# A change to a kernel

A Trainium2 kernel in raw Bass for eight cores. Each change is traced through the code before it is run; then its result is given, and at the end why.

## The inputs

From the reference program:

~~~python
kernel_name = 'mk_seq_preln_d1_jaxref_2048_46e308'
~~~

The reference program's inputs, by name, type and shape, before any split over the cores:

~~~text
L0_attn_x: float32 [4, 4096, 2048]
L0_attn_Wq: float32 [2048, 2048]
L0_attn_Wk: float32 [2048, 2048]
L0_attn_Wv: float32 [2048, 2048]
L0_attn_Wo: float32 [2048, 2048]
L0_attn_norm_w: float32 [2048]
L0_ffn_gate_w: float32 [8, 2048]
L0_ffn_w1: float32 [8, 1024, 2048]
L0_ffn_w2: float32 [8, 2048, 1024]
L0_ffn_w3: float32 [8, 1024, 2048]
L0_ffn_ws1: float32 [1024, 2048]
L0_ffn_ws2: float32 [2048, 1024]
L0_ffn_ws3: float32 [1024, 2048]
~~~

## The kernel

This version passes the check below. Parts that the changes do not touch are left out, as marked.

~~~python
from collections import deque
import numpy as np
import concourse.bass as bass
import concourse.mybir as mybir
from concourse.bass_utils import run_bass_kernel_spmd
from concourse.alu_op_type import AluOpType as OP
F32 = mybir.dt.float32
BF16 = mybir.dt.bfloat16
I32 = mybir.dt.int32
U32 = mybir.dt.uint32
AF = mybir.ActivationFunctionType
AX = mybir.AxisListType
D = 2048
H = 16
TOK = 2048
PRE = 384
CAP = 640
NX = 8
SLOTS = NX * CAP
EPS_LN = 1e-5
EPS_RMS = 4e-6
FAR = 65536.0
SMALL = 2.0 ** -32
BACK = 2.0 ** 64
SB0 = 16512
BLOCKS = [(8, 8, [(0, 512), (512, 512)])]
BLOCKS += [(e, CAP // 128, [(0, 256), (256, CAP - 256)]) for e in range(NX)]
BLOCKS += [(8, 8, [(0, 512), (512, 512)])]
NB = len(BLOCKS)
NARROW = 128
HN = {}
YN = {}
# ... lines 33 to 42 left out
NRING = 17
NACC = 10
ABUF = [0, 1, 2, 3, 4, 0, 1, 2] + [3, 4, 0, 1, 2, 5] + [3, 4, 0, 1, 2, 5] + [6, 7, 8, 9]
AUSE = [ABUF[:_a].count(ABUF[_a]) for _a in range(24)]
MIXES = ((), (0,), (1, 2), (3,), (4, 5), (6,), (7, 8), (9,))
QH = [(0, 0), (1, 0), (0, 1), (1, 1), (0, 2), (1, 2), (2, 0), (2, 1), (2, 2), (3, 0), (3, 1), (3, 2),
# ... lines 49 to 51 left out
NG = len(QH)
SLOT = {qh: g for g, qh in enumerate(QH)}
NT = [4 if q else 3 for q, h in QH]
NS = [4 if q in (1, 2, 3) else 3 for q, h in QH]
ON, PH, TC = [], [], []
# ... lines 57 to 65 left out
VAT = {1: [(0, 1, 0), (0, 1, 1)], 2: [(1, 0, 0), (1, 0, 1)], 3: [(1, 1, 0), (1, 1, 1)],
# ... lines 67 to 73 left out
VU = [(0, 0, 0), (0, 0, 1)] + [u for g in sorted(VAT) for u in VAT[g]]
VN = {u: i for i, u in enumerate(VU)}
VSLOT = {u: g for g in VAT for u in VAT[g]}
NV = len(VU)
WVUSE = ((1, 3, 5, 7), (0, 2, 4, 6))
WVBUF = {j: b for b in range(2) for j in WVUSE[b]}
NX1 = 19
NSTG = 7
LN_AT = {0: (7,), 1: (8,), 2: (9,), 3: (10,), 4: (11, 12), 5: (13,), 6: (14,), 7: (15,), 8: (16,), 9: (17, 18)}
WBUF = [h if h < 3 else (h - 3) % 2 for h in range(H)]
WUSE = [1 if h < 3 else (h - 3) // 2 + 2 for h in range(H)]
WPREV = [h - 3 if h < 5 else h - 2 for h in range(H)]
CPY = {}
for _j in range(24):
    CPY[8, _j] = len(CPY)
NSH = len(CPY)
# ... lines 90 to 92 left out
NCP = len(CPY)
COPY0 = 14
COPIES = [("wo", i) for i in range(16)] + sorted(CPY, key=CPY.get)
COPY_AT = {g: [] for g in range(NG)}
for _i, _c in enumerate(COPIES):
    COPY_AT[COPY0 + _i * (SLOT[2, 15] - COPY0) // len(COPIES)].append(_c)
LATE = ((1, 2), (3, 4), (6,))
def t_count(g, n):
    return TC[g] + n + 1
def own(g):
    return ON[g]
def v_first(g):
    units = VAT.get(g, ())
    alone = len(units) == 1 and g + 1 < NG and QH[g + 1][0] == 0
    return () if alone else units[0:1]
def v_second(g):
    units = VAT.get(g, ())
    return units[len(v_first(g)):]
def ln_index(q, i):
    return i if q == 0 else 3 + (q - 1) * 4 + i
def ln_tile(L):
    return (0, L) if L < 3 else (1 + (L - 3) // 4, (L - 3) % 4)
class Kernel:
    def __init__(self):
        nc = self.nc = bass.Bass("TRN2", target_bir_lowering=False)
        din = lambda n, s: nc.dram_tensor(n, s, F32, kind="ExternalInput").ap()
# ... lines 119 to 129 left out
        self.out = nc.dram_tensor("out", [TOK, D], F32, kind="ExternalOutput").ap()
        dint = lambda n, s, dt: nc.dram_tensor(n, s, dt, kind="Internal").ap()
# ... lines 132 to 134 left out
        self.eo = dint("eo", [SLOTS, D], BF16)
# ... lines 136 to 166 left out
        self.T = at("T", [128, 3, 128], F32, o + 18048)
# ... lines 168 to 209 left out
        gg = [at("gg%d" % i, [128, D], BF16, p)
              for i, p in enumerate((16384, 36864, 57344, 114688, 118784, 61440))]
        self.gg = [gg[0:2], gg[2:4], gg[4:6]]
# ... lines 213 to 216 left out
        self.wr = [at("wr%d" % i, [128, D], BF16, p) for i, p in enumerate(ring)]
# ... lines 218 to 223 left out
        self.ps = nc.alloc_psum_tensor("ps", [128, 8, 512], F32)
# ... lines 225 to 227 left out
        sem = nc.alloc_semaphore
# ... lines 229 to 245 left out
        self.d_gg = [sem("d_gg%d" % i) for i in range(3)]
        self.d_wr = [sem("d_wr%d" % i) for i in range(NRING)]
        self.p_iota = sem("p_iota")
        self.v_cst = sem("v_cst")
        self.v_tmp = sem("v_tmp")
# ... lines 251 to 298 left out
        self.t_h = sem("t_h")
        self.t_u3 = sem("t_u3")
        self.t_y = sem("t_y")
        self.t_xg = sem("t_xg")
# ... lines 303 to 309 left out
        self.v_cmb = sem("v_cmb")
        self.v_mix = sem("v_mix")
        self.f_go = sem("f_go")
        self.f_x = sem("f_x")
# ... lines 314 to 321 left out
        self.f_st = sem("f_st")
        self.banks = deque([(0, None), (1, None), (2, None)])
        self.bank = {}
    def part(self, t, off, dims):
        b = t[:, :]
        return bass.AP(tensor=b.tensor, offset=b.offset + off, ap=[list(b.ap[0])] + dims)
    def halves(self, t, off, step, nt):
        return self.part(t, off, [[65, nt], [step, 2], [1, 64]])
    def groups(self, t, off, nt):
        return self.part(t, off, [[520, 2], [65, nt], [1, 64]])
    def tiles(self, t, nt):
        return self.part(t, 0, [[128, nt], [64, 2], [1, 64]])
    def pbf(self, b):
        return self.ps[:, b, :].bitcast(BF16)
    def take(self, t, key, freed):
        b, cond = self.banks.popleft()
        if cond:
            t.wait_ge(cond[0], cond[1])
        self.banks.append((b, freed))
        self.bank[key] = b
        return b
    def pe_ln(self, t, L):
        q, i = ln_tile(L)
        t.wait_ge(self.v_xn1, L + 1)
        for hf in range(2):
            b = self.take(t, ("ln", L, hf), (self.a_ln, 2 * L + hf + 1))
            for k in range(8):
                ins = t.transpose(self.pbf(b)[:, k * 128:(k + 1) * 128],
                                  self.xp[L % NSTG][:, (8 * hf + k) * 128:(8 * hf + k + 1) * 128],
                                  self.iden[:, :])
            ins.then_inc(self.t_ln, 1)
    def x_of(self, q):
        return self.xT[q - 1] if q else self.xpT
    def pe_k(self, t, g):
        q, h = QH[g]
        w = 512 if q else PRE
        t.wait_ge(self.d_wk[WBUF[h]], 16 * WUSE[h])
        t.wait_ge(self.a_ln, 2 * (ln_index(q, 3 if q else 2) + 1))
        b = self.take(t, ("k", g), (self.a_th1, g + 1))
        for k in range(16):
            ins = t.matmul(self.ps[:, b, 0:w], self.wk[WBUF[h]][:, k * 128:(k + 1) * 128],
                           self.x_of(q)[:, k, 0:w], start=(k == 0), stop=(k == 15))
        ins.then_inc(self.t_k, 1)
    def pe_q(self, t, g, half):
        q, h = QH[g]
        if half == 0:
            t.wait_ge(self.d_wq[WBUF[h]], 16 * WUSE[h])
            self.take(t, ("q", g), (self.v_qt, own(g)))
        b = self.bank["q", g]
        for k in range(8 * half, 8 * half + 8):
            ins = t.matmul(self.ps[:, b, :], self.wq[WBUF[h]][:, k * 128:(k + 1) * 128],
                           self.x_of(q)[:, k, :], start=(k == 0), stop=(k == 15))
        if half:
            ins.then_inc(self.t_q, 1)
# ... lines 376 to 390 left out
    def v_tile(self, g, i):
        q, h = QH[g]
        r = 4 * q - 1 + i if q else i
        return self.v[h // 2 % 2][:, r, (h % 2) * 128:(h % 2 + 1) * 128]
    def pe_wo(self, t, n, dg, f0=0, f1=16):
        if f0 == 0:
            t.wait_ge(self.a_sq, own(SLOT[n // 4 + 1, 15]))
            self.take(t, ("wo", n, dg), (self.v_y1, 4 * n + dg + 1))
        b = self.bank["wo", n, dg]
        for f in range(f0, f1):
            if n == 0 and f % 4 == 0:
                t.wait_ge(self.d_wo[f // 4], 64)
            ins = t.matmul(self.ps[:, b, :], self.ob[:, f, n * 128:(n + 1) * 128],
                           self.wo[f // 4][:, f % 4, dg * 512:(dg + 1) * 512], start=(f == 0), stop=(f == 15))
        if f1 == 16:
            ins.then_inc(self.t_wo, 1)
    def x2_of(self, n):
        return self.s0x[n // 4][:, n % 4, :] if n < 8 else self.x2T[:, :]
    def pe_x2(self, t, n, take):
        t.wait_ge(self.v_xn2, n + 1)
        for hf in range(2):
            b = take(t, ("x2", n, hf), (self.a_x2, 2 * n + hf + 1))
            for k in range(8):
                ins = t.transpose(self.pbf(b)[:, k * 128:(k + 1) * 128],
                                  self.xn2[n % 3][:, (8 * hf + k) * 128:(8 * hf + k + 1) * 128],
                                  self.iden[:, :])
            ins.then_inc(self.t_x2, 1)
    def pe_gate(self, t, n, take):
        t.wait_ge(self.a_x2, 2 * n + 2)
        b = take(t, ("gate", n), (self.v_lg, n + 1))
        for k in range(16):
            ins = t.matmul(self.ps[:, b, 0:8], self.x2_of(n)[:, k * 128:(k + 1) * 128],
                           self.gw[:, k * 8:(k + 1) * 8], start=(k == 0), stop=(k == 15))
        ins.then_inc(self.t_gate, 1)
    def pe_rank(self, t, n, take):
        t.wait_ge(self.v_sel, n + 1)
        b = take(t, ("rank", n), (self.v_cnt, n + 1))
        t.matmul(self.ps[:, b, 0:8], self.tri[:, :], self.sel[:, :], start=True, stop=True)
        t.matmul(self.ps[:, b, 8:16], self.ones[:, :], self.sel[:, :],
                 start=True, stop=True).then_inc(self.t_rank, 1)
    def pe_left(self, t, step, take):
        if step == 1:
            self.pe_gate(t, 14, take)
        elif step == 2:
            self.pe_x2(t, 15, take)
        elif step == 3:
            self.pe_rank(t, 14, take)
            self.pe_gate(t, 15, take)
        elif step == 6:
            self.pe_rank(t, 15, take)
    def pe_ss(self, t, g):
        q, h = QH[g]
        t.wait_ge(self.a_sq, own(g))
        if own(g) == 64:
            t.wait_ge(self.a_rc, 1)
        for i in range(4):
            c = 4 * (q - 1) + i
            ins = t.matmul(self.ps[:, 7, c:c + 1], self.sq[:, i * 128:(i + 1) * 128], self.ones[:, 0:1],
                           start=(own(g) == 1 and i == 0), stop=(h == 15), skip_group_check=True)
        ins.then_inc(self.t_ss, 1)
    def pe_kt(self, t, g):
        t.wait_ge(self.v_kd, g + 1)
        if g:
            t.wait_ge(self.a_kT, g)
        for i in range(NS[g]):
            ins = t.transpose(self.pbf(4)[:, i * 128:(i + 1) * 128],
                              self.kd[:, i * 128:(i + 1) * 128], self.iden[:, :])
        ins.then_inc(self.t_kT, 1)
    def pe_sc(self, t, g):
        t.wait_ge(self.v_qt, own(g))
        if own(g) > 1:
            t.wait_ge(self.v_mask, own(g) - 1)
        for i in range(4):
            c = i * 128
            ins = t.matmul(self.ps[:, 3, c:c + 128], self.kd[:, c:c + 128],
                           self.qt[own(g) % 2][:, c:c + 128], start=True, stop=True)
        ins.then_inc(self.t_sc, 1)
    def pe_u(self, t, g):
        q, h = QH[g]
        t.wait_ge(self.a_kT, g + 1)
        t.wait_ge(self.a_v, VN[h // 2, q, 1] + 1)
        if g:
            t.wait_ge(self.v_T, TC[g])
        for i in range(NS[g]):
            ins = t.matmul(self.ps[:, 5, i * 128:(i + 1) * 128], self.kT[:, i * 128:(i + 1) * 128],
                           self.v_tile(g, i), start=True, stop=True)
        ins.then_inc(self.t_u, 1)
    def pe_o(self, t, g):
        t.wait_ge(self.v_mask, own(g))
        t.wait_ge(self.a_sp, 4 * own(g))
        if own(g) > 1:
            t.wait_ge(self.a_sq, own(g) - 1)
        for i in range(4):
            c = i * 128
            t.matmul(self.ps[:, 6, c:c + 128], self.v_tile(g, i), self.scb[:, c:c + 128],
                     start=True, stop=False)
            ins = t.matmul(self.ps[:, 6, c:c + 128], self.Sp[:, c:c + 128],
                           self.qt[own(g) % 2][:, c:c + 128], start=False, stop=True)
        ins.then_inc(self.t_o, 1)
    def pe_program(self, t):
# ... lines 491 to 557 left out
    def pe_xg(self, t, e):
        for j in range(5):
            n = 5 * e + j
            t.wait_ge(self.d_xst[j], 16 * (e + 1))
            for hf in range(2):
                b = self.take(t, ("xg", n, hf), (self.v_xg if hf else self.a_xg, n + 1))
                for k in range(8):
                    ins = t.transpose(self.pbf(b)[:, k * 128:(k + 1) * 128],
                                      self.xst[j][:, (8 * hf + k) * 128:(8 * hf + k + 1) * 128],
                                      self.iden[:, :])
            ins.then_inc(self.t_xg, 1)
    def pe_ffn(self, t):
        self.banks.appendleft((7, (self.a_rc, 2)))
        for b in range(NB):
            self.pe_hidden(t, b, BLOCKS[b][2])
            if b == 0:
# ... lines 574 to 582 left out
            self.pe_down(t, b)
            if 0 < b < NB - 1:
                banks = deque(self.banks)
                with t.If(count[b - 1] > 512):
                    self.pe_fifth(t, b, True)
                self.banks = banks
                with t.Else():
                    self.pe_fifth(t, b, False)
    def pe_hidden(self, t, b, splits):
        if 0 < b < NB - 1:
            t.wait_ge(self.a_xg, 5 * b)
            t.wait_ge(self.v_xg, 5 * b)
        for ic in range(8):
            for wh in range(2):
                c = 24 * b + 2 * ic + wh
                t.wait_ge(self.d_wr[c % NRING], 16 * (c // NRING + 1))
                for s, (off, w) in enumerate(splits):
                    n = HN[b, ic, s]
                    if b == 0 and ic == 0 and wh == 0:
                        t.wait_ge(self.a_x2, 8 * (s + 1))
                    if b == NB - 1 and ic == 0 and wh == 0:
                        t.wait_ge(self.d_s3x[s], 64)
                    bk = self.take(t, (wh, b, ic, s), (self.v_g, n) if wh else (self.a_sil, n))
                    if s and 0 < b < NB - 1:
                        self.pe_tail(t, b, c, wh, bk)
                        continue
                    for k in range(16):
                        if b == 0:
                            rhs = self.s0x[s][:, :, k * 128:(k + 1) * 128]
                        elif b < NB - 1:
                            rhs = self.xg[(b - 1) % 2][:, k, off:off + w]
                        else:
                            rhs = self.s3x[s][:, :, k * 128:(k + 1) * 128]
                        ins = t.matmul(self.ps[:, bk, 0:w], self.wr[c % NRING][:, k * 128:(k + 1) * 128], rhs,
                                       start=(k == 0), stop=(k == 15))
                    ins.then_inc(self.t_u3 if wh else self.t_h, 1)
            if b == 0 and ic < 3:
                for step in LATE[ic]:
                    self.pe_left(t, step, self.take)
    def pe_tail(self, t, b, c, wh, bk):
        cols = self.cols[b - 1]
        for k in range(16):
            ins = t.matmul(self.ps[:, bk, 0:CAP - 256].shape_from_register(cols),
                           self.wr[c % NRING][:, k * 128:(k + 1) * 128],
                           self.xg[(b - 1) % 2][:, k, 256:CAP].shape_from_register(cols),
                           start=(k == 0), stop=(k == 15))
        ins.then_inc(self.t_u3 if wh else self.t_h, 1)
    def pe_down(self, t, b):
        nt, splits = BLOCKS[b][1], BLOCKS[b][2]
        t.wait_ge(self.v_g, HN[b, 7, len(splits) - 1])
        for ic in range(8):
            c = 24 * b + 16 + ic
            t.wait_ge(self.d_wr[c % NRING], 16 * (c // NRING + 1))
        for tt in range(4 if nt == 5 else nt):
            for dg in range(4):
                self.pe_y(t, b, tt, dg)
    def pe_y(self, t, b, tt, dg):
        n = YN[b, tt, dg]
        if b == 0:
            freed = (self.v_z, n)
        elif b < NB - 1:
            m = (b - 1) * 10 + tt * 2 + dg // 2 + 1
            freed = (self.v_eo, m) if dg % 2 else (self.a_eo, m)
        else:
            freed = (self.v_cmb, n - YN[NB - 2, CAP // 128 - 1, 3])
        bk = self.take(t, ("y", b, tt, dg), freed)
        for ic in range(8):
            c = 24 * b + 16 + ic
            if 0 < b < NB - 1:
                lhs = self.gb[:, ic, tt * 128:(tt + 1) * 128]
            else:
                lhs = (self.g3 if b else self.g0)[tt // 4][:, ic, (tt % 4) * 128:(tt % 4 + 1) * 128]
            ins = t.matmul(self.ps[:, bk, :], lhs, self.wr[c % NRING][:, dg * 512:(dg + 1) * 512],
                           start=(ic == 0), stop=(ic == 7))
        ins.then_inc(self.t_y, 1)
    def pe_fifth(self, t, b, some):
        for dg in range(4):
            if some:
                self.pe_y(t, b, 4, dg)
                continue
            m = (b - 1) * 10 + 8 + dg // 2 + 1
            bk = self.take(t, ("y", b, 4, dg), (self.v_eo, m) if dg % 2 else (self.a_eo, m))
            c = 24 * b + 16
            t.matmul(self.ps[:, bk, 0:8], self.gb[:, 0, 0:128], self.wr[c % NRING][:, 0:8],
                     start=True, stop=True).then_inc(self.t_y, 1)
    def pe_general(self, t):
# ... lines 669 to 697 left out
    def act_ln(self, a, L):
        q, i = ln_tile(L)
        for hf in range(2):
            a.wait_ge(self.t_ln, 2 * L + hf + 1)
            b = self.bank["ln", L, hf]
            a.copy(self.x_of(q)[:, 8 * hf:8 * hf + 8, i * 128:(i + 1) * 128],
                   self.pbf(b).rearrange("p (k t) -> p k t", t=128)).then_inc(self.a_ln, 1)
    def act_rs(self, a, tiles):
        for L in tiles:
            a.wait_ge(self.v_ag1, L + 1)
            a.activation(self.mvp[:, L, 2:3], self.mvp[:, L, 1:2], AF.Ln, bias=EPS_LN).then_inc(self.a_tmp, 1)
            self.na_tmp += 1
        a.wait_ge(self.a_tmp, self.na_tmp)
        for L in tiles:
            a.activation(self.mvp[:, L, 3:4], self.mvp[:, L, 2:3], AF.Exp, scale=-0.5).then_inc(self.a_rs1, 1)
    def act_rcol(self, a, c0, c1, n):
        a.wait_ge(self.t_ss, n)
        a.activation(self.rcol[:, 16 + c0:16 + c1], self.ps[:, 7, c0:c1], AF.Ln, scale=1.0 / D,
                     bias=EPS_RMS).then_inc(self.a_tmp, 1)
        self.na_tmp += 1
        a.wait_ge(self.a_tmp, self.na_tmp)
        a.activation(self.rcol[:, c0:c1], self.rcol[:, 16 + c0:16 + c1], AF.Exp,
                     scale=-0.5).then_inc(self.a_rc, 1)
    def act_rs2(self, a, n):
        a.wait_ge(self.v_ag2, n + 1)
        a.activation(self.mv2[:, 2:3], self.mv2[:, 1:2], AF.Ln, bias=EPS_LN).then_inc(self.a_tmp, 1)
        self.na_tmp += 1
        a.wait_ge(self.a_tmp, self.na_tmp)
        a.activation(self.mv2[:, 3:4], self.mv2[:, 2:3], AF.Exp, scale=-0.5).then_inc(self.a_rs2, 1)
    def act_v(self, a, u):
# ... lines 728 to 731 left out
        if j >= 2 and q == 0:
            a.wait_ge(self.t_u, SLOT[0, 2 * j - 3] + 1)
        elif j >= 2:
            a.wait_ge(self.t_o, own(SLOT[q, 2 * j - 3]))
        a.wait_ge(self.t_v, n + 1)
# ... lines 737 to 739 left out
    def act_gates(self, a, g):
        a.wait_ge(self.a_th1, g + 1)
        if g:
            a.wait_ge(self.v_scan, g)
        src = self.tiles(self.th, NT[g])
        a.activation(self.halves(self.AB, 1, 520, NT[g]), src, AF.Tanh, scale=0.25, bias=0.25)
        a.activation(self.halves(self.AB, 261, 520, NT[g]), src, AF.Exp, scale=-0.5,
                     bias=-0.5).then_inc(self.a_w, 1)
    def act_th1(self, a, g):
        w = 128 * NT[g]
        a.wait_ge(self.t_k, g + 1)
        if g and own(g - 1):
            a.wait_ge(self.v_qq, own(g - 1))
        if g:
            a.wait_ge(self.a_w, g)
        a.activation(self.th[:, 0:w], self.ps[:, self.bank["k", g], 0:w], AF.Tanh,
                     scale=0.5).then_inc(self.a_th1, 1)
# ... lines 757 to 773 left out
    def act_x2(self, a, n):
        if n >= 8:
            a.wait_ge(self.d_x2, 16 * n)
            a.wait_ge(self.t_gate, n)
        for hf in range(2):
            a.wait_ge(self.t_x2, 2 * n + hf + 1)
            a.copy(self.x2_of(n)[:, 1024 * hf:1024 * (hf + 1)],
                   self.pbf(self.bank["x2", n, hf])).then_inc(self.a_x2, 1)
    def act_ex(self, a, n):
        a.wait_ge(self.v_mx, n + 1)
        if n:
            a.wait_ge(self.v_idx, n)
        a.activation(self.ex[:, :], self.mx[:, :], AF.Exp, bias=self.rt[:, 0:1],
                     accum_out=self.rt[:, 1:2]).then_inc(self.a_ex, 1)
    def act_kt(self, a, g):
        w = 128 * NS[g]
        a.wait_ge(self.t_kT, g + 1)
        if g:
            a.wait_ge(self.t_u, g)
        a.copy(self.kT[:, 0:w], self.pbf(4)[:, 0:w]).then_inc(self.a_kT, 1)
    def act_sp(self, a, g):
        h = QH[g][1]
        a.wait_ge(self.v_Gs, own(g))
        a.wait_ge(self.v_T, t_count(PH[g], NS[PH[g]] - 1))
        if own(g) > 1:
            a.wait_ge(self.t_o, own(g) - 1)
        for i in range(4):
            if i:
                a.wait_ge(self.v_T, t_count(g, i - 1))
            src = self.Tt[:, i - 1, :] if i else self.T[:, h % 3, :]
            a.mul(self.Sp[:, i * 128:(i + 1) * 128], src, self.Gs[:, g % 2, i:i + 1]).then_inc(self.a_sp, 1)
    def act_thq(self, a, g):
        a.wait_ge(self.t_q, own(g))
        a.wait_ge(self.a_w, g + 1)
        a.activation(self.th[:, :], self.ps[:, self.bank["q", g], :], AF.Tanh,
                     scale=0.5).then_inc(self.a_thq, 1)
# ... lines 810 to 889 left out
    def act_ffn(self, a):
        for b, (e, nt, splits) in enumerate(BLOCKS):
            for ic in range(8):
                for s, (off, w) in enumerate(splits):
                    n = HN[b, ic, s]
                    a.wait_ge(self.t_h, n)
                    if n > 2:
# ... lines 897 to 903 left out
            if b < NX:
                for j in range(5):
                    n = 5 * b + j
                    a.wait_ge(self.t_xg, n + 1)
                    a.copy(self.xg[b % 2][:, 0:8, j * 128:(j + 1) * 128],
                           self.pbf(self.bank["xg", n, 0]).rearrange("p (k t) -> p k t", t=128)
                           ).then_inc(self.a_xg, 1)
            if 0 < b < NB - 1:
                for tt in range(nt):
                    m = (b - 1) * 5 + tt
# ... lines 914 to 919 left out
    def dve_stats(self, v, L):
        v.wait_ge(self.d_xp[L % NSTG], 16 * (L // NSTG + 1))
        if L:
            v.wait_ge(self.v_ag1, L)
        for j in range(4):
            ins = v.bn_stats(self.st1[:, 6 * j:6 * j + 6], self.xp[L % NSTG][:, 512 * j:512 * (j + 1)])
        ins.then_inc(self.v_tmp, 1)
        self.nv_tmp += 1
        v.wait_ge(self.v_tmp, self.nv_tmp)
        v.bn_aggr(self.mvp[:, L, 0:2], self.st1[:, :]).then_inc(self.v_ag1, 1)
    def dve_norm(self, v, L):
        v.wait_ge(self.a_rs1, L + 1)
        src = self.xp[L % NSTG]
        v.tensor_scalar(src[:, :], src[:, :], self.mvp[:, L, 0:1], self.mvp[:, L, 3:4],
                        OP.subtract, OP.mult).then_inc(self.v_xn1, 1)
    def dve_gates(self, v, g):
        v.wait_ge(self.a_w, g + 1)
        f = self.groups(self.AB, 1, NT[g])
        w = self.groups(self.AB, 261, NT[g])
        v.tensor_scalar(f, f, 0.5, 0.5, OP.mult, OP.add)
        v.tensor_single_scalar(w, w, 1.0, OP.add).then_inc(self.v_f2, 1)
# ... lines 941 to 955 left out
    def dve_G(self, v, g):
# ... lines 957 to 972 left out
        if q:
            v.wait_ge(self.v_G, g + 1)
            v.tensor_scalar(self.Gs[:, g % 2, 0:nt], Gt[:, 0:nt], BACK, None, OP.mult).then_inc(self.v_Gs, 1)
    def dve_mask(self, v, g):
        v.wait_ge(self.t_sc, own(g))
        if own(g) > 1:
            v.wait_ge(self.t_o, own(g) - 1)
        mb = self.mask[:, :]
        mk = bass.AP(tensor=mb.tensor, offset=mb.offset, ap=[list(mb.ap[0]), [0, 4], [1, 128]])
        v.tensor_tensor(self.scb[:, :].rearrange("p (i t) -> p i t", t=128),
                        self.ps[:, 3, :].rearrange("p (i t) -> p i t", t=128), mk,
                        OP.mult).then_inc(self.v_mask, 1)
    def dve_state(self, v, g):
# ... lines 986 to 993 left out
        for i in range(n):
# ... lines 995 to 999 left out
            src = self.Tt[:, i - 1, :] if i else self.T[:, h % 3, :]
            dst = self.T[:, h % 3, :] if last else self.Tt[:, i, :]
            if q or i:
                v.scalar_tensor_tensor(dst, src, self.G[:, g % 2, i:i + 1],
                                       self.ps[:, 5, i * 128:(i + 1) * 128],
                                       OP.mult, OP.add).then_inc(self.v_T, 1)
            else:
                v.tensor_copy(dst, self.ps[:, 5, 0:128]).then_inc(self.v_T, 1)
    def dve_q(self, v, g):
        b = self.bank["q", g]
        v.wait_ge(self.a_thq, own(g))
        v.scalar_tensor_tensor(self.ps[:, b, :], self.th[:, :], 1.0, self.ps[:, b, :],
                               OP.add, OP.mult).then_inc(self.v_qq, 1)
        v.wait_ge(self.v_qq, own(g))
        v.wait_ge(self.v_scan, g + 1)
        if own(g) > 2:
            v.wait_ge(self.t_o, own(g) - 2)
        v.tensor_tensor(self.tiles(self.qt[own(g) % 2], 4), self.ps[:, b, :].rearrange(
            "p (i s t) -> p i s t", s=2, t=64), self.halves(self.FW, 260, 261, 4),
            OP.mult).then_inc(self.v_qt, 1)
    def dve_norm2(self, v, n):
        v.wait_ge(self.a_rs2, n + 1)
        if n >= 3:
            v.wait_ge(self.d_sc[n % 3], 32 * (n // 3))
            v.wait_ge(self.t_x2, 2 * (n - 2))
        v.tensor_scalar(self.xn2[n % 3][:, :], self.y1[n % 2][:, :], self.mv2[:, 0:1], self.mv2[:, 3:4],
                        OP.subtract, OP.mult).then_inc(self.v_xn2, 1)
    def dve_lg(self, v, n):
        v.wait_ge(self.t_gate, n + 1)
        if n:
            v.wait_ge(self.v_sel, n)
        v.tensor_copy(self.lg[:, :], self.ps[:, self.bank["gate", n], 0:8]).then_inc(self.v_lg, 1)
    def dve_pick(self, v, n):
# ... lines 1033 to 1040 left out
        v.max_index(self.ix[:, :], self.mx[:, :], self.lg[:, :])
        v.tensor_scalar(self.rt[:, 0:1], self.mx[:, 0:1], -1.0, None, OP.mult).then_inc(self.v_mx, 1)
        v.wait_ge(self.v_mx, n + 1)
        v.tensor_copy(self.rt[:, 2:4], self.ix[:, 0:2]).then_inc(self.v_tmp, 1)
        self.nv_tmp += 1
        v.wait_ge(self.v_tmp, self.nv_tmp)
        v.tensor_scalar(self.m12[:, 0, :], self.iota8[:, :], self.rt[:, 2:3], None, OP.is_equal)
        v.tensor_scalar(self.m12[:, 1, :], self.iota8[:, :], self.rt[:, 3:4], None,
                        OP.is_equal).then_inc(self.v_tmp, 1)
        self.nv_tmp += 1
        v.wait_ge(self.v_tmp, self.nv_tmp)
        v.tensor_tensor(self.sel[:, :], self.m12[:, 0, :], self.m12[:, 1, :], OP.add).then_inc(self.v_sel, 1)
    def dve_rank(self, v, n):
        b = self.bank["rank", n]
        v.wait_ge(self.t_rank, n + 1)
        if n:
            v.wait_ge(self.v_cnt, n)
        v.tensor_tensor(self.r8[:, :], self.ps[:, b, 0:8], self.cnt[:, :], OP.add).then_inc(self.v_tmp, 1)
        self.nv_tmp += 1
        v.wait_ge(self.v_tmp, self.nv_tmp)
        v.tensor_tensor(self.cnt[:, :], self.ps[:, b, 8:16], self.cnt[:, :], OP.add).then_inc(self.v_cnt, 1)
    def dve_place(self, v, n):
# ... lines 1063 to 1072 left out
        v.wait_ge(self.v_tmp, self.nv_tmp)
        v.tensor_scalar(rt[:, 6:8], rt[:, 4:6], float(CAP), None, OP.is_ge)
        v.tensor_scalar(rt[:, 10:12], self.ex[:, 0:2], rt[:, 8:9], None, OP.mult)
        v.scalar_tensor_tensor(rt[:, 12:14], rt[:, 2:4], float(CAP), rt[:, 4:6], OP.mult,
                               OP.add).then_inc(self.v_tmp, 1)
# ... lines 1078 to 1083 left out
        v.tensor_tensor(self.wts[:, n, :], rt[:, 10:12], rt[:, 14:16], OP.subtract)
        v.tensor_scalar(self.mr[:, 0, :], self.m12[:, 0, :], rt[:, 14:15], None,
                        OP.mult).then_inc(self.v_tmp, 1)
        self.nv_tmp += 1
# ... lines 1088 to 1090 left out
        if n == 15:
# ... lines 1092 to 1098 left out
            v.wait_ge(self.v_tmp, self.nv_tmp)
            v.tensor_scalar(self.wide[:, :], self.r8[:, :], float(CAP - 256), None, OP.min)
            v.reduce_max(self.flag[:, 0:1], self.cnt[:, :], axis=AX.X).then_inc(self.v_flag, 1)
    def dve_left(self, v, step):
        if step in (1, 4):
            self.dve_pick(v, 14 + step // 4)
        elif step in (3, 6):
            self.dve_place(v, 13 + step // 3)
    def dve_wo(self, v):
# ... lines 1108 to 1148 left out
    def dve_clear(self, v):
        v.memset(self.ones[:, :], 1.0)
        v.memset(self.rst[:, :], 0.0)
        v.memset(self.AB[:, :], 0.0).then_inc(self.v_tmp, 1)
        self.nv_tmp += 1
        v.wait_ge(self.v_tmp, self.nv_tmp)
        v.memset(self.part(self.rst, 0, [[65, 16]]), SMALL)
        v.memset(self.cnt[:, :], 0.0).then_inc(self.v_cst, 1)
# ... lines 1157 to 1160 left out
        self.dve_stats(v, 0)
        self.dve_stats(v, 1)
        self.dve_norm(v, 0)
        self.dve_stats(v, 2)
        self.dve_norm(v, 1)
        self.dve_norm(v, 2)
        v.wait_ge(self.v_cst, 2)
        self.dve_gates(v, 0)
        self.dve_chain(v, 0)
        self.dve_G(v, 0)
        self.dve_stats(v, 3)
        self.dve_stats(v, 4)
        self.dve_norm(v, 3)
        self.dve_stats(v, 5)
        self.dve_norm(v, 4)
        self.dve_stats(v, 6)
        self.dve_norm(v, 5)
        self.dve_norm(v, 6)
        v.memset(self.zt[:, :], 0.0).then_inc(self.v_cst, 1)
        for g in range(NG):
            q = QH[g][0]
            after = g + 1 < NG and QH[g + 1][0] > 0
            if g + 1 < NG:
                self.dve_gates(v, g + 1)
            for L in LN_AT.get(g, ()):
                self.dve_stats(v, L)
            if q:
                self.dve_mask(v, g)
            self.dve_state(v, g)
            if g + 1 < NG:
                self.dve_chain(v, g + 1)
                if after:
                    self.dve_q(v, g + 1)
                self.dve_G(v, g + 1)
            for L in LN_AT.get(g, ()):
                self.dve_norm(v, L)
        self.dve_wo(v)
        self.dve_ffn(v)
        v.wait_ge(self.v_flag, 1)
        r = v.value_load(self.flag[0:1, 0:1])
        with v.If(r > CAP):
            self.dve_general(v)
    def dve_mix(self, v, T):
        b, u = ABUF[8 + T], AUSE[8 + T]
        y = self.acc[b]
        g1, g2 = self.gg[T % 3]
        v.wait_ge(self.d_acc[b], 16 * (u + 1))
        v.wait_ge(self.d_gg[T % 3], 32 * (T // 3 + 1))
        v.scalar_tensor_tensor(y[:, :], g1[:, :], self.wts[:, T, 0:1], y[:, :], OP.mult,
                               OP.add).then_inc(self.v_tmp, 1)
        self.nv_tmp += 1
        v.wait_ge(self.v_tmp, self.nv_tmp)
        v.scalar_tensor_tensor(y[:, :], g2[:, :], self.wts[:, T, 1:2], y[:, :], OP.mult,
                               OP.add).then_inc(self.v_mix, 1)
    def dve_ffn(self, v):
        for b, (e, nt, splits) in enumerate(BLOCKS):
            for ic in range(8):
                for s, (off, w) in enumerate(splits):
                    n = HN[b, ic, s]
                    v.wait_ge(self.a_sil, n)
                    v.wait_ge(self.t_u3, n)
                    dst = (self.gb[:, ic, off:off + w] if 0 < b < NB - 1
                           else (self.g3 if b else self.g0)[s][:, ic, :])
                    v.tensor_tensor(dst, self.sil[n % 2][:, 0:w], self.ps[:, self.bank[1, b, ic, s], 0:w],
                                    OP.mult).then_inc(self.v_g, 1)
                if b == 0 and ic < 3:
                    if ic:
                        self.dve_rank(v, 13 + ic)
                    if ic < 2:
                        self.dve_lg(v, 14 + ic)
                    for step in LATE[ic]:
                        self.dve_left(v, step)
                if b == NB - 1:
                    for T in MIXES[ic]:
                        self.dve_mix(v, T)
            if b < NX:
                for j in range(5):
                    n = 5 * b + j
                    v.wait_ge(self.t_xg, n + 1)
                    v.tensor_copy(self.xg[b % 2][:, 8:16, j * 128:(j + 1) * 128],
                                  self.pbf(self.bank["xg", n, 1]).rearrange("p (k t) -> p k t", t=128)
                                  ).then_inc(self.v_xg, 1)
            if b == 0:
                for tt in range(nt):
                    y = self.acc[ABUF[tt]]
                    v.wait_ge(self.d_acc[ABUF[tt]], 16 * (AUSE[tt] + 1))
                    for dg in range(4):
                        sl = slice(dg * 512, (dg + 1) * 512)
                        v.wait_ge(self.t_y, YN[b, tt, dg])
                        v.tensor_tensor(y[:, sl], self.ps[:, self.bank["y", b, tt, dg], :], y[:, sl],
                                        OP.add).then_inc(self.v_z, 1)
            elif b < NB - 1:
                for tt in range(nt):
                    m = (b - 1) * 5 + tt
# ... lines 1255 to 1260 left out
            else:
                for tt in range(nt):
                    T = 8 + tt
                    y = self.acc[ABUF[T + 8]]
                    if T < 14:
                        self.dve_mix(v, T + 2)
                    v.wait_ge(self.v_mix, T + 1)
                    for dg in range(4):
                        sl = slice(dg * 512, (dg + 1) * 512)
# ... lines 1270 to 1287 left out
                    for dg in range(4):
                        sl = slice(dg * 512, (dg + 1) * 512)
                        ins = v.scalar_tensor_tensor(self.fo[:, sl], self.ps[:, 4 + dg, :],
                                                     self.cov[:, 4 * blk + tt, e:e + 1], self.fo[:, sl],
                                                     OP.mult, OP.add)
                    ins.then_inc(self.f_add, 1)
                    n += 1
    def pool_wk(self, p, h):
        if h >= 3:
            p.wait_ge(self.t_k, SLOT[4, WPREV[h]] + 1)
        p.dma_start(self.wk[WBUF[h]][:, :], self.wk_t[h, :, :]).then_inc(self.d_wk[WBUF[h]], 16)
    def pool_wq(self, p, h):
        if h >= 3:
            p.wait_ge(self.t_q, own(SLOT[4, WPREV[h]]))
        p.dma_start(self.wq[WBUF[h]][:, :], self.wq_t[h, :, :]).then_inc(self.d_wq[WBUF[h]], 16)
    def pool_wv(self, p, j):
        w = WVBUF[j]
        c = WVUSE[w].index(j)
        if c:
            p.wait_ge(self.t_v, VN[WVUSE[w][c - 1], 4, 1] + 1)
        for hf in range(2):
            p.dma_start(self.wv[w][:, 2048 * hf:2048 * (hf + 1)],
                        self.wv_t[j, :, 2048 * hf:2048 * (hf + 1)]).then_inc(self.d_wv[w][hf], 16)
    def pool_x(self, p, L):
        if L >= NSTG:
            p.wait_ge(self.t_ln, 2 * (L - NSTG) + 2)
        src = self.x_pre[L * 128:(L + 1) * 128, :] if L < 3 else self.x_own[(L - 3) * 128:(L - 2) * 128, :]
        p.dma_start(self.xp[L % NSTG][:, :], src).then_inc(self.d_xp[L % NSTG], 16)
    def pool_copy(self, p, c):
        if c[0] == "wo":
            p.dma_start(self.wob[c[1], :, :], self.wo_t[c[1], :, :]).then_inc(self.d_cp, 16)
        else:
            p.dma_start(self.wcb[CPY[c], :, :], self.w_block(c[0], c[1])).then_inc(self.d_cp, 16)
    def w_block(self, e, j):
        return self.w2_t[e, j - 16, :, :] if j >= 16 else (self.w3_t if j % 2 else self.w1_t)[e, j // 2, :, :]
    def pool_scatter(self, p, n):
        p.wait_ge(self.v_idx, n + 1)
        p.wait_ge(self.v_xn2, n + 1)
        if n == 0:
            p.wait_ge(self.d_zero, 16 * (SLOTS // 128))
        for c in range(2):
            p.indirect_dma_start(self.xs[:, :],
                                 bass.IndirectOffsetOnAxis(self.idx[:, n, c:c + 1].bitcast(U32), 0),
                                 self.xn2[n % 3][:, :], None, bounds_check=self.limit,
                                 oob_is_err=False).then_inc(self.d_sc[n % 3], 16)
    def pool_gather(self, p, T):
        if T < 3:
            for i in range(2):
                p.wait_ge(self.d_eo[i], 16 * 20)
            p.wait_ge(self.d_x2, 16 * 16)
            p.wait_ge(self.t_gate, 16)
        else:
            p.wait_ge(self.v_mix, T - 2)
        for c in range(2):
            p.indirect_dma_start(self.gg[T % 3][c][:, :], None, self.eo[:, :],
                                 bass.IndirectOffsetOnAxis(self.idx[:, T, c:c + 1].bitcast(U32), 0),
                                 bounds_check=self.limit, oob_is_err=False).then_inc(self.d_gg[T % 3], 16)
    def pool_chunk(self, p, c):
        b, j = c // 24, c % 24
        e = BLOCKS[b][0]
        if c == 0:
            p.wait_ge(self.t_o, 64)
            p.wait_ge(self.d_cp, 16 * len(COPIES))
        elif c == 2:
            p.wait_ge(self.t_wo, 64)
        elif c == 14:
            for i in range(3):
                p.wait_ge(self.d_sc[i], 32 * len(range(i, 16, 3)))
            p.wait_ge(self.t_x2, 32)
        elif c == 16:
            p.wait_ge(self.d_x2, 16 * 16)
            p.wait_ge(self.t_gate, 16)
        elif c >= NRING:
            o, i = (c - NRING) // 24, (c - NRING) % 24
            if i < 16:
                p.wait_ge(self.t_u3, HN[o, i // 2, len(BLOCKS[o][2]) - 1])
            else:
                p.wait_ge(self.t_y, YN[o, BLOCKS[o][1] - 1, 3])
        src = self.wcb[CPY[e, j], :, :] if (e, j) in CPY else self.w_block(e, j)
        p.dma_start(self.wr[c % NRING][:, :], src).then_inc(self.d_wr[c % NRING], 16)
    def pool_program(self, p):
        self.limit = p.to_reg(SLOTS - 1)
        p.iota(self.xrow[:, :], [[-1, 128]], channel_multiplier=1,
               allow_small_or_imprecise_dtypes=True).then_inc(self.p_iota, 1)
        p.iota(self.iota8[:, :], [[1, 8]], channel_multiplier=0,
               allow_small_or_imprecise_dtypes=True).then_inc(self.p_iota, 1)
        for L in range(3):
            self.pool_x(p, L)
        self.pool_wk(p, 0)
        self.pool_wv(p, 0)
        for L in range(3, 7):
            self.pool_x(p, L)
        self.pool_wq(p, 0)
        self.pool_wk(p, 1)
        self.pool_wq(p, 1)
        p.dma_start(self.nw[:, :], self.nw_t[:, :]).then_inc(self.d_cst, 16)
        p.dma_start(self.gw[:, :], self.gw_t[:, :]).then_inc(self.d_cst, 16)
        self.pool_x(p, 7)
        self.pool_x(p, 8)
        self.pool_wv(p, 1)
        self.pool_wk(p, 2)
        self.pool_wq(p, 2)
        for L in range(9, NX1):
            self.pool_x(p, L)
        for g, (q, h) in enumerate(QH):
            for nh in range(3, H):
                if SLOT[4, WPREV[nh]] == g:
                    self.pool_wk(p, nh)
                    self.pool_wq(p, nh)
            for j in range(2, 8):
                w = WVUSE[WVBUF[j]]
                if VSLOT[w[w.index(j) - 1], 4, 1] == g:
                    self.pool_wv(p, j)
            for c in COPY_AT[g]:
                p.wait_ge(self.t_k, g + 1)
                self.pool_copy(p, c)
        self.pool_chunk(p, 0)
        self.pool_chunk(p, 1)
        for n in range(14):
            self.pool_scatter(p, n)
        for c in range(2, 14):
            self.pool_chunk(p, c)
        self.pool_scatter(p, 14)
        self.pool_scatter(p, 15)
        for c in range(14, 24 * NB):
            if c == 24 * NB - 6:
                for T in range(3):
                    self.pool_gather(p, T)
            if c == 24 * NB - 2:
                self.pool_gather(p, 3)
            self.pool_chunk(p, c)
        for T in range(4, 16):
            self.pool_gather(p, T)
        p.wait_ge(self.v_flag, 1)
        r = p.value_load(self.flag[0:1, 0:1])
        with p.If(r > CAP):
            p.wait_ge(self.f_go, 1)
            n = 0
            for e in range(NX):
                for blk in range(4):
                    u = 4 * e + blk
                    if u:
                        p.wait_ge(self.f_y, 4 * u)
                    for ic in range(8):
                        p.dma_start(self.f2[ic][:, :], self.w2_t[e, ic, :, :]).then_inc(self.f_w2, 16)
                    for ic in range(8):
                        if n:
                            p.wait_ge(self.f_h, n)
                        p.dma_start(self.f13[0][:, :], self.w1_t[e, ic, :, :]).then_inc(self.f_w13, 16)
                        p.dma_start(self.f13[1][:, :], self.w3_t[e, ic, :, :]).then_inc(self.f_w13, 16)
                        n += 1
    def sp_x(self, s, n):
        if n == 0:
            s.wait_ge(self.t_u, SLOT[4, 13] + 1)
            s.wait_ge(self.t_o, own(SLOT[4, 13]))
        elif n == 1:
            s.wait_ge(self.t_v, NV)
        else:
            s.wait_ge(self.d_y1[n % 2], 16 * (n // 2))
            s.wait_ge(self.v_xn2, n - 1)
        s.dma_start(self.y1[n % 2][:, :], self.x_own[n * 128:(n + 1) * 128, :]).then_inc(self.d_xr[n % 2], 16)
    def sp_wo(self, s, i):
        s.wait_ge(self.t_k, SLOT[i + 1, 15] + 1)
        s.wait_ge(self.t_q, own(SLOT[i + 1, 15]))
        s.wait_ge(self.t_v, VN[7, i + 1, 1] + 1)
        for f in range(4):
            s.dma_start(self.wo[i][:, f, :], self.wob[4 * i + f, :, :]).then_inc(self.d_wo[i], 16)
    def sp_y1(self, s, n):
        s.wait_ge(self.v_y1, 4 * (n + 1))
        s.dma_start(self.y1d[n * 128:(n + 1) * 128, :], self.y1[n % 2][:, :]).then_inc(self.d_y1[n % 2], 16)
    def sp_x2(self, s, n):
        s.wait_ge(self.a_x2, 2 * (n + 1))
        s.dma_start(self.x2d[n, :, :], self.x2_of(n)).then_inc(self.d_x2, 16)
    def sp_acc(self, s, a):
        T = a if a < 8 else a - 8
        b, u = ABUF[a], AUSE[a]
        if u:
            s.wait_ge(self.d_out[b], 16 * u)
        elif b < 2:
            s.wait_ge(self.d_y1[b], 16 * 8)
            s.wait_ge(self.v_xn2, 15 + b)
        elif b < 6:
            s.wait_ge(self.t_u3, HN[0, 7, 1])
            s.wait_ge(self.d_x2, 16 * 16)
        else:
            s.wait_ge(self.t_u3, HN[NB - 1, 7, 1])
        if 8 <= a < 16:
            s.wait_ge(self.d_out[ABUF[a - 8]], 16 * (AUSE[a - 8] + 1))
        s.dma_start(self.acc[b][:, :], self.y1d[T * 128:(T + 1) * 128, :]).then_inc(self.d_acc[b], 16)
    def sp_out(self, s, a):
        T = a if a < 8 else a - 8
        b = ABUF[a]
        if a < 8:
            s.wait_ge(self.v_z, 4 * (a + 1))
            dst = self.y1d
        else:
            if T < 8:
                s.wait_ge(self.v_mix, T + 1)
            else:
                s.wait_ge(self.v_cmb, 4 * (T - 7))
            dst = self.out
        s.dma_start(dst[T * 128:(T + 1) * 128, :], self.acc[b][:, :]).then_inc(self.d_out[b], 16)
    def sp_last(self, s):
        for dg in range(4):
            sl = slice(dg * 512, (dg + 1) * 512)
            s.wait_ge(self.v_cmb, 29 + dg)
            s.dma_start(self.out[15 * 128:16 * 128, sl], self.acc[ABUF[23]][:, sl]).then_inc(
                self.d_out[ABUF[23]], 16)
    def sp_xst(self, s, e, j):
        if e == 0 and j == 0:
            for i in range(3):
                s.wait_ge(self.d_sc[i], 32 * len(range(i, 16, 3)))
            s.wait_ge(self.t_wo, 64)
        if e:
            s.wait_ge(self.t_xg, 5 * (e - 1) + j + 1)
        r = e * CAP + j * 128
        s.dma_start(self.xst[j][:, :], self.xs[r:r + 128, :]).then_inc(self.d_xst[j], 16)
    def sp_program(self, s):
# ... lines 1506 to 1535 left out
        for e in range(NX):
# ... lines 1537 to 1539 left out
            for tt in range(5):
# ... lines 1541 to 1543 left out
                r = e * CAP + tt * 128
                s.dma_start(self.eo[r:r + 128, :], self.eos[m % 2][:, :]).then_inc(self.d_eo[m % 2], 16)
                if e == 6 and tt < 4:
                    s.wait_ge(self.t_u3, HN[7, 7, 1])
                    s.wait_ge(self.d_x2, 16 * 16)
                    s.dma_start(self.s3x[0][:, tt, :], self.x2d[8 + tt, :, :]).then_inc(self.d_s3x[0], 16)
# ... lines 1550 to 1569 left out
        with s.If(r > CAP):
            s.wait_ge(self.t_y, YN[NB - 1, 7, 3])
            s.nop().then_inc(self.f_go, 1)
            n = 0
            for e in range(NX):
                for blk in range(4):
# ... lines 1576 to 1580 left out
                    for tt in range(4):
                        T = 4 * blk + tt
# ... lines 1583 to 1589 left out
    def build(self):
        self.xrow = self.ramp
        with self.nc.Block() as blk:
            blk.tensor(self.pe_program)
            blk.scalar(self.act_program)
            blk.vector(self.dve_program)
            blk.gpsimd(self.pool_program)
            blk.sync(self.sp_program)
        mybir.codegen_inst_isa_subclasses(self.nc)
        return self.nc
ORDER = np.concatenate([np.arange(63, -1, -1), np.arange(64, 128)])
def _rows(x):
    return np.ascontiguousarray(x.reshape(-1, 128, D)[:, ORDER, :].reshape(-1, D))
def _tile_weights(inp):
    g = lambda n: np.asarray(inp[n])
    Wq, Wk, Wv, Wo = g("L0_attn_Wq"), g("L0_attn_Wk"), g("L0_attn_Wv"), g("L0_attn_Wo")
    def qk_tile(W):
        return np.ascontiguousarray(
            W.reshape(H, 128, 16, 128).transpose(0, 3, 2, 1).reshape(H, 128, D))
    w1 = np.concatenate([g("L0_ffn_w1"), g("L0_ffn_ws1")[None]], axis=0)
    w3 = np.concatenate([g("L0_ffn_w3"), g("L0_ffn_ws3")[None]], axis=0)
    w2 = np.concatenate([g("L0_ffn_w2"), g("L0_ffn_ws2")[None]], axis=0)
    w13 = lambda w: np.ascontiguousarray(
        w.reshape(9, 8, 128, 16, 128).transpose(0, 1, 4, 3, 2).reshape(9, 8, 128, D))
    return dict(
        wq_t=qk_tile(Wq), wk_t=qk_tile(Wk),
        wv_t=np.ascontiguousarray(
# ... lines 1617 to 1623 left out
def make_in_maps(inp):
    x = np.asarray(inp["L0_attn_x"])
    w = _tile_weights(inp)
    maps = []
    for core in range(8):
        b, half = core // 2, core % 2
        m = dict(w)
        m["x_own"] = _rows(x[b, half * TOK:(half + 1) * TOK, :])
        pre = x[b, TOK - PRE:TOK, :] if half else np.zeros((PRE, D), np.float32)
        m["x_pre"] = _rows(pre)
        maps.append(m)
    return maps
def kernel(**inp):
    maps = make_in_maps(inp)
    nc = Kernel().build()
    res = run_bass_kernel_spmd(nc, maps, core_ids=list(range(8)))
    out = np.empty((4, 4096, D), np.float32)
    for core in range(8):
        b, half = core // 2, core % 2
        o = res.results[core]["out"].reshape(16, 128, D)
        t = np.empty_like(o)
        t[:, ORDER, :] = o
        out[b, half * TOK:(half + 1) * TOK, :] = t.reshape(TOK, D)
    return out
~~~

## The check

Each version is built for the chip and then run in the instruction-level simulator with its race detector on. The run must end, and the outputs must be finite and agree with the reference within bounds. A version can fail by a data race, a semaphore race, a deadlock, NaN or inf, wrong values, a read of memory that it has not written, or a refusal by the build. The simulator fills memory that was never written with NaN and refuses most reads of bytes that still belong to an earlier tile. The race detector takes semaphore waits and drains, with what follows from them, as order. Queue order serves between TensorE's matmuls and transposes, except in the row-tile case below; on another engine it does not order a compute instruction's write after an earlier compute instruction's read, whatever the distance. It also counts as data races, when nothing orders them, two engines on one PSUM bank and 32-partition quadrant, reads included; two matmuls from different row tiles of one tiling mode into one bank and quadrant; and two Pool instructions in which different Q7 cores both read or both write the same 16 partitions, the cores being counted from each operand's start partition. A wait on an engine's compute instruction covers its earlier compute instructions. Most reads of SBUF or PSUM bytes last written under another tensor's name are refused, padding included.

## Change 1, to the kernel above

~~~diff
--- before.py
+++ after.py
@@ -1203,9 +1203,11 @@
     def dve_mix(self, v, T):
         b, u = ABUF[8 + T], AUSE[8 + T]
         y = self.acc[b]
-        g1, g2 = self.gg[T % 3]
+        g1, sem1, n1 = self.gg_of(T, 0)
+        g2, sem2, n2 = self.gg_of(T, 1)
         v.wait_ge(self.d_acc[b], 16 * (u + 1))
-        v.wait_ge(self.d_gg[T % 3], 32 * (T // 3 + 1))
+        v.wait_ge(sem1, n1)
+        v.wait_ge(sem2, n2)
         v.scalar_tensor_tensor(y[:, :], g1[:, :], self.wts[:, T, 0:1], y[:, :], OP.mult,
                                OP.add).then_inc(self.v_tmp, 1)
         self.nv_tmp += 1
@@ -1330,18 +1332,27 @@
                                  bass.IndirectOffsetOnAxis(self.idx[:, n, c:c + 1].bitcast(U32), 0),
                                  self.xn2[n % 3][:, :], None, bounds_check=self.limit,
                                  oob_is_err=False).then_inc(self.d_sc[n % 3], 16)
+    def gg_of(self, T, c):
+        if T < 3:
+            return self.gg[T][c], self.d_gg[T], 32
+        r = 24 * (NB - 1) + 2 * ((T - 3) % 8) + c
+        n = r // NRING + 1 + (T - 3) // 8 + 1
+        return self.wr[r % NRING], self.d_wr[r % NRING], 16 * n
     def pool_gather(self, p, T):
         if T < 3:
             for i in range(2):
                 p.wait_ge(self.d_eo[i], 16 * 20)
             p.wait_ge(self.d_x2, 16 * 16)
             p.wait_ge(self.t_gate, 16)
+        elif T < 11:
+            p.wait_ge(self.t_u3, HN[NB - 1, T - 3, 1])
         else:
-            p.wait_ge(self.v_mix, T - 2)
+            p.wait_ge(self.v_mix, T - 7)
         for c in range(2):
-            p.indirect_dma_start(self.gg[T % 3][c][:, :], None, self.eo[:, :],
+            dst, sem, _ = self.gg_of(T, c)
+            p.indirect_dma_start(dst[:, :], None, self.eo[:, :],
                                  bass.IndirectOffsetOnAxis(self.idx[:, T, c:c + 1].bitcast(U32), 0),
-                                 bounds_check=self.limit, oob_is_err=False).then_inc(self.d_gg[T % 3], 16)
+                                 bounds_check=self.limit, oob_is_err=False).then_inc(sem, 16)
     def pool_chunk(self, p, c):
         b, j = c // 24, c % 24
         e = BLOCKS[b][0]
@@ -1413,10 +1424,8 @@
             if c == 24 * NB - 6:
                 for T in range(3):
                     self.pool_gather(p, T)
-            if c == 24 * NB - 2:
-                self.pool_gather(p, 3)
             self.pool_chunk(p, c)
-        for T in range(4, 16):
+        for T in range(3, 16):
             self.pool_gather(p, T)
         p.wait_ge(self.v_flag, 1)
         r = p.value_load(self.flag[0:1, 0:1])
~~~

### Trace

Step 1. The diff, hunk by hunk.
- `dve_mix`: the sources become `gg_of(T, 0)` and `gg_of(T, 1)`, and the single wait on `d_gg[T % 3]` becomes two waits.
- New `gg_of`: T < 3 keeps `self.gg[T]` with `d_gg[T]` at 32. From T = 3 it returns `wr[r % NRING]`, `d_wr[r % NRING]` and `16 * n`.
- `pool_gather`: T in 3..10 waits on `t_u3`, and T in 11..15 waits on `v_mix >= T - 7`. The destination and semaphore come from `gg_of`.
- `pool_program`: gather 3 leaves the chunk loop, so gathers 3..15 all follow the last chunk.

Step 2. Constants. `BLOCKS` has 1 + 8 + 1 entries, so NB = 10. Chunks run 0..239, and block 9 owns 216..239. NRING = 17. Chunks 216..231 are the w1/w3 pieces of block 9 and 232..239 are its w2 pieces. The lines that fill `HN` are left out. It is used as a running count over (b, ic, s), and only its relative order is needed here.

Step 3. T = 0, 1, 2. Each `d_gg[T]` receives two increments of 16, and DVE waits for 32 on it. Later gathers no longer use `gg`, so nothing reuses these buffers. Before the change T = 0 waited for 32 * 1 too, so the counts agree. These three close.

Step 4. Operand legality. `wr%d` is `[128, D]` BF16, the shape and dtype of `gg%d`. An indirect DMA into SBUF from the Pool queue is legal, and DVE reads two SBUF tensors starting at partition 0. The name read is the name the gather writes. This closes.

Step 5. Slots for the first round, r = 216 + 2 * (T - 3) + c.
- T = 3: r = 216, 217, slots 12, 13 (216 = 12 * 17 + 12).
- T = 4: r = 218, 219, slots 14, 15.
- T = 5: r = 220, 221, slots 16, 0.
- T = 6: r = 222, 223, slots 1, 2.
- T = 10: r = 230, 231, slots 9, 10.

The waited `t_u3 >= HN[9, T - 3, 1]` says PE has finished chunks 2(T - 3) and 2(T - 3) + 1 of block 9, which are exactly the r values. Question: is chunk r the last tenant of its slot before the gather?

Step 6. The ring continues past r. Chunk r + 17 takes the same slot. For r = 216 that is chunk 233, which exists. `pool_chunk(233)` computes o = (233 - 17) // 24 = 9 and i = 0, waits on `t_u3 >= HN[9, 0, 1]`, and loads w2 piece j = 17 into `wr[12]`. In the same way 234..237 take slots 13..16, 238 takes slot 0 and 239 takes slot 1. So r = 216..222 are all superseded by w2 pieces. From r = 223 upward, r + 17 >= 240 does not exist, so slots 2..10 really are free after their hidden matmuls.

Step 7. Who still needs slots 12..16, 0, 1? `pe_down(9)` waits for `d_wr[c % NRING] >= 16 * (c // NRING + 1)` for c = 232..239. Then `pe_y` reads `self.wr[c % NRING][:, dg * 512:(dg + 1) * 512]` in all 32 output groups. For c = 233 this is `wr[12]`, with the semaphore at 16 * 14 = 224. The gather of T = 3, c = 0 writes `wr[12]` after only `t_u3 >= HN[9, 0, 1]`, which chunk 233 had already required. No `t_y` wait of block 9 stands in front of it.

Step 8. Is the gather at least ordered after the load of chunk 233? Pool issues 233, then 234..239, then the gather. The last wait among them is chunk 239's, with i = 6, on `t_u3 >= HN[9, 3, 1]`. PE reaches that count inside `pe_hidden`, before it waits for `d_wr[12] >= 224` in `pe_down`. Pool itself never waits on `d_wr[12]`. The Trainium skill's DMA page states that two DMAs on one queue are not ordered in their writes, and that only the completion semaphore orders them. The two writes to `wr[12]`, w2 piece and gathered rows, are therefore unordered on every schedule. The same holds for slots 13..16, 0 and 1.

Step 9. Counts. Chunk 216 is increment 216 // 17 + 1 = 13 on `d_wr[12]`, chunk 233 is the 14th, and the gather is the 15th. `gg_of(3, 0)` gives n = 12 + 1 + 0 + 1 = 14, a wait for 224, which chunk 233 alone can meet. DVE mixes T = 3 at ic = 3 through `MIXES`, so it can read w2 weights in `wr[12]`, and the gather's write is then also unordered with that read. For r = 223 (slot 2), chunk 223 is the 14th and n = 15, which is right. The error of one load is confined to the seven reused slots.

Step 10. Semaphore side. DVE's wait for 224 on `d_wr[13]` (T = 3, c = 1) can be met by the increment of chunk 234 or by that of the gather, since both may be in flight. That is a semaphore race. The data write of a DMA precedes its completion increment, so the data conflict is met before or together with it.

Step 11. Second round. T = 11 waits on `v_mix >= 4`, which covers mixes 0..3, and mix 3 was the reader of slots 12 and 13. That spacing of 8 is right for T = 11..15. The counts for slot 12 give n = 15 where the true number is 16. For T = 14, c = 1, slot 2 gives 16, which is right.

Step 12. Remaining places. Gather 3 no longer follows `v_mix >= 1`. Its source `eo` is still covered by Pool's `d_eo` waits at T = 0. Deadlock: every target is at or below what is issued, and the chunks come before the gathers, so no cycle appears. The `acc` and `wr` addresses are left out, so their overlap is not judged.

Step 13. Weighing. The certain fault is that gathers 3..5 and the first half of 6 write ring slots that chunks 233..239 fill and `pe_y` of block 9 still reads, with nothing ordering them. The semaphore ambiguity comes from the same gathers and is second. Wrong values would follow only if neither were reported. The forecast is a data race on `wr[12]`.

Verdict before the run: it fails with a data race (chance of passing: 3 in 100).

### Result

The version failed with a data race.

~~~text
RaceCondition: Single-core race (core 0)
WRITE(wr12_169) without proper synchronization with prior op READ(wr12_169) which is DVE instruction #2029, but this WRITE is only synchronized with DVE instructions through #2018. The current op is SDMA packets on SWDGE queue 0 (qPoolDynamic) engines 0,1,2,3,4,5,6,7,8,9,10,11,12,13,14,15 (#435 on engine 0).
Prior Instruction I-40756 : DVE TensorScalarPtr out=[dt.float32@y1_1_75_set:[[2048, 128], [1, 2048]]] in=[dt.bfloat16@wr12_169_set:[[2048, 128], [1, 2048]], dt.float32@wts_117_set+6:[[32, 128], [1, 1]], dt.float32@y1_1_75_set:[[2048, 128], [1, 2048]]] op0=AluOpType.mult reverse0=False op1=AluOpType.add reverse1=False apply_transpose=False is_tensor_scalar_addr=False is_scalar_tensor_tensor=True is_tensor_tensor_scan=False negate_second_output=False  update:S[v_tmp]++1
Current Instruction I-43313 :  PL DMACopy out=[dt.bfloat16@wr12_169_set:[[2048, 128], [1, 2048]]] in=[dt.bfloat16@eo_set:[[2048, 5120], [1, 2048]], dt.uint32@idx_116_set+6:[[32, 128], [1, 1]], R[Pool_val_5119_42464]] queue=qPoolDynamic mode=Copy oob_is_err=False cce_op=AluOpType.bypass single_packet=False ant_dge_precooked=False  update:S[d_wr12]+=16
~~~

## Trying a fix

Step 9 found it. The message's write is gather T = 3, c = 0 (`idx` +6) into `wr12`; DVE #2029 (`wts` +6) is mix 3, let through at 224 by chunk 233, the tenant of step 6. A repair must gather only into slots without a later chunk.

~~~diff
--- before.py
+++ after.py
@@ -1334,8 +1334,8 @@
                                  oob_is_err=False).then_inc(self.d_sc[n % 3], 16)
     def gg_of(self, T, c):
-        if T < 3:
-            return self.gg[T][c], self.d_gg[T], 32
-        r = 24 * (NB - 1) + 2 * ((T - 3) % 8) + c
-        n = r // NRING + 1 + (T - 3) // 8 + 1
+        if T < 6:
+            return self.gg[T % 3][c], self.d_gg[T % 3], 32 * (T // 3 + 1)
+        r = 24 * (NB - 1) + 8 + 2 * ((T - 6) % 4) + c
+        n = r // NRING + 1 + (T - 6) // 4 + 1
         return self.wr[r % NRING], self.d_wr[r % NRING], 16 * n
     def pool_gather(self, p, T):
@@ -1345,8 +1345,8 @@
             p.wait_ge(self.d_x2, 16 * 16)
             p.wait_ge(self.t_gate, 16)
-        elif T < 11:
-            p.wait_ge(self.t_u3, HN[NB - 1, T - 3, 1])
+        elif 6 <= T < 10:
+            p.wait_ge(self.t_u3, HN[NB - 1, T - 2, 1])
         else:
-            p.wait_ge(self.v_mix, T - 7)
+            p.wait_ge(self.v_mix, T - (2 if T < 6 else 3))
         for c in range(2):
             dst, sem, _ = self.gg_of(T, c)
~~~

Gathers 6..9 take chunks 224..231, slots 3..10, whose 14th load is the last; the gather is number 15 and `n` says 15. Rounds two and three wait for mix T - 4. Gathers 3..5 reuse `gg` after mix T - 3. Each mix follows the `t_u3` count its gather needs, so no cycle appears. The remaining risk is address overlap of `acc[6]`..`acc[9]` or `g3` with slots 3..10, left out; it likely does not exist. Chance of passing: 84 in 100.

The patched version passed the check.

The pass confirms counts and order of the patched gathers; it was not run on a chip. It cures the fault: slots 3 to 10 get no later chunk. It gives up four of eight ring pairs, and gathers 3 to 5 wait for mixes again. "A repair must gather only into slots without a later chunk" is too strong as a general rule: a slot with a later chunk can be borrowed once that chunk's readers are done, with a count that includes its load. In this kernel that would also require moving the mixes. Mix 3 stands in DVE's program before the `v_g` counts that `pe_down` waits for, so a gather 3 that waited for block 9's last `t_y` would deadlock. "It likely does not exist" guessed at left-out addresses.

## Why change 1 failed

The deciding rule is in the code: a ring slot's count must include every load issued before the gather, and its last tenant must be finished. Before the change the ring's semaphores counted only chunks, and each `gg` pair had its own `d_gg`. A chip would be harmed too: the mix may take w2 weights for rows, and the DMA page states that DMAs on one queue are not ordered in their writes.

The trace in hindsight. The forecast was right, and step 9 decided it. Steps 7, 8 and 13 put the clash with `pe_y` and chunk 233 first; the message names the mix's read, and those other pairs were not reported. One statement is false: step 12, "the chunks come before the gathers". Gathers 0 to 2 are issued at c = 24 * 10 - 6 = 234, before chunks 234 to 239. The run reported a data race and stopped there, so the semaphore race of step 10 was neither shown nor refuted. The patched version lacks both that ambiguity and the clash with `pe_down`, since slots 3 to 10 get no later chunk. The absence of a deadlock was not shown by the failing run.

To carry over. When new DMAs borrow slots of a ring, list every later load of each slot up to the last chunk, and check both that its reader is done and that the semaphore count waited for is the borrowing DMA's own increment.
